# A change to a kernel

A Trainium2 kernel in raw Bass. Each change is traced through the code before it is run; then its result is given, and at the end why.

## The inputs

The reference program's inputs, by name, type and shape:

~~~text
x: float32 [8, 256, 128]
cond_8: float32 [8, 8]
L0_cond_W_base: float32 [128, 128]
L0_cond_b_base: float32 [128]
L0_cond_As: float32 [8, 16, 128]
L0_cond_Bs: float32 [8, 128, 16]
L0_ffn_ln_w: float32 [128]
L0_ffn_Wg: float32 [128, 8]
L0_ffn_bg: float32 [8]
L0_ffn_W1a: float32 [8, 128, 512]
L0_ffn_b1a: float32 [8, 512]
L0_ffn_W1b: float32 [8, 128, 512]
L0_ffn_b1b: float32 [8, 512]
L0_ffn_W2: float32 [8, 512, 128]
L0_ffn_b2: float32 [8, 128]
L1_cond_weight: float32 [8, 128, 128]
L1_cond_mask: float32 [128, 128]
L1_cond_bias: float32 [128]
L1_ffn_ln1_w: float32 [2, 128]
L1_ffn_ln1_b: float32 [2, 128]
L1_ffn_ln2_w: float32 [2, 128]
L1_ffn_ln2_b: float32 [2, 128]
L1_ffn_wq: float32 [2, 128, 128]
L1_ffn_wk: float32 [2, 128, 128]
L1_ffn_wv: float32 [2, 128, 128]
L1_ffn_wo: float32 [2, 128, 128]
L1_ffn_bq: float32 [2, 128]
L1_ffn_bk: float32 [2, 128]
L1_ffn_bv: float32 [2, 128]
L1_ffn_bo: float32 [2, 128]
L1_ffn_gate_w: float32 [2, 128, 8]
L1_ffn_gate_b: float32 [2, 8]
L1_ffn_e_w1: float32 [2, 8, 128, 512]
L1_ffn_e_b1: float32 [2, 8, 512]
L1_ffn_e_w2: float32 [2, 8, 512, 128]
L1_ffn_e_b2: float32 [2, 8, 128]
~~~

## The kernel

This version passes the check below. Parts that the changes do not touch are left out, as marked.

~~~python
from contextlib import ExitStack
import numpy as np
import concourse.bass as bass
from concourse import mybir
F32 = mybir.dt.float32
F32R = mybir.dt.float32r
BF16 = mybir.dt.bfloat16
U32 = mybir.dt.uint32
ALU = mybir.AluOpType
ACT = mybir.ActivationFunctionType
AX = mybir.AxisListType
B, S, D = 8, 256, 128
P = 128
N = B * S
NT = N // P
TPB = S // P
BLK = 512
NBLK = N // BLK
TB = BLK // P
E = 8
F = 512
FC = F // P
EC = NBLK * FC
CH = E * EC
H, HD = 16, 8
L = 2
HG = 4
NG = H // HG
SLOT = 32
LORA_SCALE = 2.0
RMS_EPS = float(np.finfo(np.float32).eps)
LN_EPS = 1e-5
ATT_SCALE = HD ** -0.5
NEG = -1e30
PARTS = 3
ROW_OF = [0, 3 * HD, 5 * HD]
MROW = 6 * HD
MROWS = 2
RING = 3
QK_LOADS = 2 * 6 + 1
SUNITS = 12
T_FREE = 3
S_FREE = 2
PROB_FREE = 2
OT_FREE = 2
BANK_FREE = 1
GEL_FREE = 4
U_FREE = 4
ACT_FREE = 4
U32_FREE = 4
def lay(items):
    table, at = {}, 0
    for name, n in items:
        table[name] = (at, at + n)
        at += n
    return table, at
COL, NCOL = lay([("ln_w", 1), ("ln1_w", L), ("ln1_b", L), ("ln2_w", L), ("ln2_b", L), ("bq", L), ("bk", L),
                 ("b1a", E * FC), ("b1b", E * FC), ("e_b1", E * FC)])
ROW, NROW = lay([("b_base", D), ("bias", D), ("bg", E), ("gate_b0", E), ("gate_b1", E), ("bv0", D), ("bv1", D),
                 ("bo0", D), ("bo1", D), ("cond", B * E), ("iota", E)])
class Signals:
    def __init__(self, sem, tag, names):
        self.all = {n: sem(f"{tag}_{n}") for n in names.split()}
    def __getattr__(self, name):
        return self.all[name]
def build(nc, xT, As, BsT, WbT, w_er, cols_in, rows_in, Wg, W1a, W1b, W2, b2, WT, maskT,
          att_in, e_w1, e_w2, e_b1s, out):
    we_dram = [nc.dram_tensor(f"we_dram{m}", [E, N], F32, kind="Internal").ap() for m in range(2)]
    qk_dram = nc.dram_tensor("qk_dram", [PARTS, 2, HD, H * S], BF16, kind="Internal").ap()
    ids_dram = nc.dram_tensor("ids_dram", [B, 2], U32, kind="Internal").ap()
    with ExitStack() as ctx:
        def sb(name, shape, dt=F32):
            return ctx.enter_context(nc.sbuf_tensor(name, shape, dt))
        def sem(name):
            return ctx.enter_context(nc.semaphore(name))
        bank = [ctx.enter_context(nc.psum_tensor(f"bank{i}", [P, BLK], F32)) for i in range(8)]
# ... lines 77 to 80 left out
        hT_hi = sb("hT_hi", [P, N], F32R)
        hT_lo = sb("hT_lo", [P, N], F32R)
        cols = sb("cols", [P, NCOL])
        rows = sb("rows", [P, NROW])
        ident = sb("ident", [P, P])
        ident_bf = sb("ident_bf", [P, P], BF16)
        mask_q = sb("mask_q", [P, 2 * P], BF16)
        mask_k = sb("mask_k", [P, 2 * P], BF16)
        weff = sb("weff", [P, B, D])
        stat = sb("stat", [P, NT, 6])
        mv = sb("mv", [P, NT, 2])
        var = sb("var", [P, NT])
        rstd = sb("rstd", [P, NT])
        half = sb("half", [P, NT])
# ... lines 95 to 110 left out
        qp = sb("qp", [P, RING, H * S], BF16)
        kp = sb("kp", [P, RING, H * S], BF16)
# ... lines 113 to 134 left out
        (prob, vaug, oT, qk32, qkr, qks, zn, zT, onorm, onT, orec, mmax, msp) = views([
            ([2, 3 * BLK], F32), ([RING, TPB, H, SLOT], F32), ([NG, S], F32), ([2, S], F32), ([2, S], F32),
            ([PARTS, 2, S], BF16), ([TPB, D], F32), ([S], F32), ([TPB, D], F32), ([S], F32), ([TPB, H], F32),
            ([TPB, H], F32), ([TPB, MROWS, H], BF16)])
# ... lines 139 to 148 left out
        def oseq_at(b):
            return oseq[:, bass.ds(b, 1)].rearrange("p a t d -> p (a t) d")
        def col(name, i=0):
            a = COL[name][0] + i
            return cols[:, a:a + 1]
        def row(name, n=P):
            a, b = ROW[name]
            return rows[0:n, a:b]
        def mid(v, n):
            return v.rearrange("p (a d) -> p a d", a=1).to_broadcast([v.shape[0], n, v.shape[1]])
        def last(v, n):
            return v.unsqueeze(2).to_broadcast([v.shape[0], v.shape[1], n])
# ... lines 161 to 164 left out
        moe = [Signals(sem, f"x{m}", "split a b act gate scaled hi lo y yT") for m in range(2)]
        PER = {}
        PER.update({n: B for n in "st ag var rstd zn zb zT_mm zT qk_mm qk v_mm v p1 r p2 p3 mhi msp mT_mm mT".split()})
        PER.update({n: SUNITS * B for n in "s_mm red t_mm exp".split()})
        PER.update({n: TPB * (B + 1) for n in "oTT rec on".split()})
        PER.update({n: B + 1 for n in "on_mm onT wo_mm z".split()})
        PER.update(vinit=3, av=NG * B, oT=2 * B, qk_st=16 * PARTS * B, qk_ld=16 * QK_LOADS * B, m_ld=16 * MROWS * B)
        att = Signals(sem, "a", " ".join(PER))
        q = Signals(sem, "q", "mean cw_in cw_mm cw b2_mm b2 a gel ug y yx t o store ids ids_ld weT weT_mm ones")
        w_ld = [sem(f"w_ld{n}") for n in range(2)]
        r_ld = [sem(f"r_ld{n}") for n in range(2)]
        q_w = [sem(f"q_w{n}") for n in range(4)]
        block = ctx.enter_context(nc.Block())
        def expert_dram(m):
            return ([W1a, W1b], W2) if m == 0 else ([e_w1[0]], e_w2[0])
        @block.sync
        def _(sp):
            for dst, src in ((xTs[:], xT), (As_sb, As), (BsT_sb, BsT), (WbT_sb, WbT), (wer, w_er)):
                sp.dma_start(dst, src).then_inc(g.ld_lora, 16)
            sp.dma_start(cols[:], cols_in).then_inc(g.ld_vec, 16)
            sp.dma_start(rows[:], rows_in.to_broadcast([P, NROW])).then_inc(g.ld_vec, 16)
            for dst, src in ((gate_sb[:], Wg), (b2_sb[:], b2), (wt, WT), (maskT_sb, maskT), (att_w[:], att_in)):
                sp.dma_start(dst, src).then_inc(g.ld_rest, 16)
            def prepare(m):
                s = prep[m]
                sp.wait_ge(s.weT, 1)
                sp.dma_start(we_dram[m].rearrange("e (t p) -> (e t) p", t=NT), weT[:]).then_inc(s.store, 16)
                sp.wait_ge(s.store, 16)
                sp.dma_start(weT8, we_dram[m]).then_inc(s.load, 16)
# ... lines 194 to 210 left out
            def attention(l):
                s = att
                def queries_keys(a, r):
                    sp.wait_ge(s.p3, l * PER["p3"] + a + 1)
                    sp.sem_inc(g.carry_sp, 1)
                    sp.wait_ge(s.qk_ld, l * PER["qk_ld"] + 16 * QK_LOADS * a)
                    sp.sem_inc(g.carry_sp, 1)
                    for n in range(PARTS):
                        sp.dma_start(qk_dram[n].rearrange("w d (h t) -> (d h) w t", h=H),
                                     qks[:, n]).then_inc(s.qk_st, 16)
                    sp.wait_ge(s.qk_st, l * PER["qk_st"] + 16 * PARTS * (a + 1))
                    sp.sem_inc(g.carry_sp, 1)
                    for i in range(PARTS):
                        n = PARTS - i
                        a0 = ROW_OF[i]
                        for w, ring in ((0, qp), (1, kp)):
                            for j in range(n):
                                part = i if w == 0 else j
                                sp.dma_start(
                                    ring[a0 + HD * j:a0 + HD * (j + 1), r, :].rearrange("d (h t) -> d h t", h=H),
                                    qk_dram[part, w].rearrange("d (h t) -> d h t", h=H)).then_inc(s.qk_ld, 16)
                    sp.dma_start(qp[MROW:MROW + MROWS, r, :], qp[2 * 32:2 * 32 + MROWS, r, :]).then_inc(s.qk_ld, 16)
                def maxima(b, r):
                    sp.wait_ge(s.mT, l * PER["mT"] + b + 1)
                    sp.sem_inc(g.carry_sp, 1)
                    dst = qp[MROW:MROW + MROWS, r, :].rearrange("r (h t) -> r h t", h=H)
                    for n in range(MROWS):
                        sp.dma_start(dst[n:n + 1], mT[n * H:(n + 1) * H, :]).then_inc(s.m_ld, 16)
                queries_keys(0, 0)
                queries_keys(1, 1)
                maxima(0, 0)
                def step(b, k, more_a, more_b):
                    if more_a:
                        sp.wait_ge(s.exp, l * PER["exp"] + T_FREE + SUNITS * b)
                        sp.sem_inc(g.carry_sp, 1)
                        queries_keys(b + 2, (k + 2) % RING)
                    if more_b:
                        maxima(b + 1, (k + 1) % RING)
# ... lines 249 to 265 left out
            def expert_loads(i, k):
                e = sp.value_load(ids[0:1, bass.ds(4 * i + k, 1)], min_val=0, max_val=E - 1)
                sp.wait_ge(q.y, 4 * i + k + 1)
                sp.sem_inc(g.carry_sp, 1)
                sp.dma_start(w1s[:, k, :], e_w1[1][bass.ds(e, 1), :, :].rearrange("a p f -> (a p) f")
                             ).then_inc(q_w[k], 16)
                sp.dma_start(w2s[:, k], second[bass.ds(e, 1)].rearrange("a p c d -> (a p) c d")
                             ).then_inc(q_w[k], 16)
                sp.dma_start(b1s[:, k, :], e_b1s[bass.ds(e, 1)].rearrange("a p c -> (a p) c")
                             ).then_inc(q_w[k], 16)
            def store(b):
                sp.wait_ge(q.o, b + 1)
                sp.sem_inc(g.carry_sp, 1)
                sp.dma_start(out[bass.ds(b, 1)].rearrange("a (t p) d -> p (a t) d", p=P), oseq_at(b)
                             ).then_inc(q.store, 16)
# ... lines 281 to 291 left out
        def _(pool):
# ... lines 293 to 296 left out
            pool.memset(half[:], -0.5).then_inc(g.masks, 1)
            pool.memset(mask_q[:], 0.0).then_inc(g.masks, 1)
            pool.memset(mask_k[:], 0.0).then_inc(g.masks, 1)
            pool.wait_ge(g.ident, 2)
            pool.tensor_copy(ident_bf[:], ident[:]).then_inc(g.ident, 1)
            pool.wait_ge(g.masks, 3)
            pool.affine_select(out=mask_q[:, P:2 * P], in_=mask_q[:, P:2 * P], compare_op=ALU.is_ge, fill=NEG,
                               base=0, pattern=[[-1, P]], channel_multiplier=1).then_inc(g.masks, 1)
            pool.affine_select(out=mask_k[:, 0:P], in_=mask_k[:, 0:P], compare_op=ALU.is_ge, fill=NEG,
                               base=0, pattern=[[1, P]], channel_multiplier=-1).then_inc(g.masks, 1)
            def power(before, after):
                pool.wait_ge(before, 1)
                pool.tensor_tensor(rstd[:], var[:], half[:], ALU.pow).then_inc(after, 1)
            power(g.ms, g.rms)
            pool.wait_ge(g.ld_rest, 16 * 5)
            pool.tensor_tensor(wt, wt, mid(maskT_sb, E), ALU.mult).then_inc(g.mixmask, 1)
            pool.memset(qp[:].bitcast(F32), 0.0).then_inc(g.pad, 1)
            pool.memset(kp[:].bitcast(F32), 0.0).then_inc(g.pad, 1)
            pool.wait_ge(g.pad, 2)
            pool.memset(kp[32:64, :, :], 1.0).then_inc(g.pad, 1)
            pool.wait_ge(g.pad, 3)
            pool.memset(z[:, 0:TPB, :], 0.0).then_inc(g.pad, 1)
# ... lines 319 to 330 left out
            def attention(l):
                s = att
                pool.wait_ge(moe[l].lo, U32_FREE + CH)
                v = vaug.rearrange("p r k h s -> p (r k h) s")
                pool.memset(v, 0.0).then_inc(s.vinit, 1)
                pool.memset(oT.rearrange("p a b -> p (a b)"), 1.0).then_inc(s.vinit, 1)
                pool.wait_ge(s.vinit, l * PER["vinit"] + 2)
                pool.memset(v[:, :, HD:HD + 1], 1.0).then_inc(s.vinit, 1)
                def norm(b):
                    pool.wait_ge(s.var, l * PER["var"] + b + 1)
                    pool.tensor_tensor(rstd[:, 0:TPB], var[:, 0:TPB], half[:, 0:TPB], ALU.pow).then_inc(s.rstd, 1)
                    pool.wait_ge(s.zn, l * PER["zn"] + b + 1)
                    zb = z[:, bass.ds(TPB * (b + 1), TPB), :]
                    pool.tensor_tensor(zb, zb, mid(row(f"bo{l}"), TPB), ALU.add).then_inc(s.zb, 1)
                norm(0)
                norm(1)
# ... lines 347 to 354 left out
        def _(act):
# ... lines 356 to 381 left out
                def nonlinear(i, kk):
                    k = 2 * EC * i + kk
                    e, c = kk // EC, kk % FC
                    act.wait_ge(s.a, k + 1)
                    if m == 0:
                        act.wait_ge(s.gate, k + 1)
                    else:
                        act.wait_ge(s.scaled, 2 * EC + k - 3)
                    act.activation(act_s[:, kk % 4, :], bank[kk % n_a][:], func,
                                   bias=bias1[:, e, 0, c:c + 1]).then_inc(s.act, 1)
                def high(i, kk):
                    k = 2 * EC * i + kk
                    act.wait_ge(s.scaled, 2 * EC + k + 1)
                    act.wait_ge(s.y, k + 1)
                    act.activation(u_hi[:, kk % U_FREE, :], u32[:, kk % U32_FREE, :], ACT.Copy).then_inc(s.hi, 1)
                def body(i, end):
                    for kk in range(2 * EC):
                        if kk + 2 < end:
                            if kk + 2 < 2 * EC:
                                nonlinear(i, kk + 2)
                            else:
                                nonlinear(i + 1, kk + 2 - 2 * EC)
                        high(i, kk)
# ... lines 405 to 411 left out
            def attention(l):
                s = att
                def norm_T(a):
                    act.wait_ge(s.zT_mm, l * PER["zT_mm"] + a + 1)
                    act.activation(zT, bank[0][:, 0:S], ACT.Identity, bias=col("ln1_b", l),
                                   scale=col("ln1_w", l)).then_inc(s.zT, 1)
                def part(a, n):
                    if n == 0:
                        act.wait_ge(s.qk, l * PER["qk"] + a + 1)
                        act.wait_ge(s.qk_st, l * PER["qk_st"] + 16 * PARTS * a)
                        act.activation(qks[:, 0], qk32, ACT.Copy).then_inc(s.p1, 1)
                    else:
                        act.wait_ge(s.r, l * PER["r"] + a + 1)
                        act.activation(qks[:, 1], qkr, ACT.Copy).then_inc(s.p2, 1)
                def exps(b, gr):
                    for t in range(3):
                        act.wait_ge(s.t_mm, l * PER["t_mm"] + SUNITS * b + 3 * gr + t + 1)
                        if t == 0:
                            act.wait_ge(s.av, l * PER["av"] + NG * b + gr + 1)
                        act.activation(prob[:, gr % 2, t * BLK:(t + 1) * BLK], bank[4 + t][:], ACT.Exp,
                                       scale=ATT_SCALE).then_inc(s.exp, 1)
                def attended(b, r):
                    act.wait_ge(s.av, l * PER["av"] + PROB_FREE + NG * b + 2 * r + 2)
                    act.wait_ge(s.oTT, l * PER["oTT"] + TPB * (b + 1))
                    act.activation(oT[:, 2 * r:2 * r + 2, :], bank[7][:].rearrange("p (g t) -> p g t", g=2),
                                   ACT.Copy).then_inc(s.oT, 1)
                def normal_T(d1):
                    act.wait_ge(s.on_mm, l * PER["on_mm"] + d1)
                    act.activation(onT, bank[0][:, 0:S], ACT.Copy).then_inc(s.onT, 1)
                def maxima_T(b):
                    act.wait_ge(s.mT_mm, l * PER["mT_mm"] + b + 1)
                    act.wait_ge(s.m_ld, l * PER["m_ld"] + 16 * MROWS * b)
                    act.activation(mT[:], bank[2][0:MROWS * H, 0:P].bitcast(BF16), ACT.Copy).then_inc(s.mT, 1)
                def step(b, more_a, more_b):
                    if more_a:
                        norm_T(b + 2)
                        part(b + 2, 0)
                    exps(b, 0)
                    if more_a:
                        part(b + 2, 1)
                    normal_T(b + 1)
                    exps(b, 1)
                    if more_b:
                        maxima_T(b + 1)
                    exps(b, 2)
                    attended(b, 0)
                    exps(b, 3)
                    attended(b, 1)
                if l == 0:
                    act.sem_inc(s.exp, T_FREE)
                    act.sem_inc(s.oT, OT_FREE)
                    act.sem_inc(s.onT, BANK_FREE)
                for a in range(2):
# ... lines 465 to 501 left out
        def _(dve):
            lines = [0]
            def line(ins):
                lines[0] += 1
                ins.then_inc(g.line, 1)
                dve.wait_ge(g.line, lines[0])
# ... lines 508 to 511 left out
            for j in range(2):
                dve.wait_ge(g.weff_mm, j + 1)
                dve.tensor_tensor(weff[:, 4 * j:4 * j + 4, :], bank[j][:].rearrange("p (b o) -> p b o", b=4),
                                  mid(WbT_sb, 4), ALU.add).then_inc(g.weff_ok, 1)
            dve.wait_ge(g.ld_vec, 32)
            for j in range(NBLK):
                dve.wait_ge(g.h0_mm, j + 1)
                dve.tensor_tensor(hn[:, TB * j:TB * (j + 1), :], bank[2 + j][:].rearrange("p (t o) -> p t o", t=TB),
                                  mid(row("b_base"), TB), ALU.add).then_inc(g.h0_ok, 1)
            dve.wait_ge(g.sq, NT)
            dve.tensor_scalar(var[:], stat[:, :, 0], 1.0 / D, RMS_EPS, ALU.mult, ALU.add).then_inc(g.ms, 1)
# ... lines 523 to 526 left out
            def layer_norm(s):
# ... lines 528 to 532 left out
                line(ins)
                dve.tensor_scalar(var[:], mv[:, :, 1], LN_EPS, None, ALU.add).then_inc(s.var, 1)
                dve.wait_ge(s.rstd, 1)
                for t in range(NT):
# ... lines 537 to 563 left out
            def prepare(m):
                s = prep[m]
                for j in range(NBLK):
                    v = slice(j * BLK, (j + 1) * BLK)
                    dve.wait_ge(s.hT, j + 1)
                    dve.tensor_copy(hT_hi[:, v], hT[:, v]).then_inc(s.hi, 1)
                    dve.wait_ge(s.hi, j + 1)
                    dve.tensor_tensor(hT_lo[:, v], hT[:, v], hT_hi[:, v].bitcast(F32), ALU.subtract
                                      ).then_inc(s.lo, 1)
                dve.wait_ge(s.logits, 1)
                route(s, P, NT, bank[2][:, 0:NT * E].rearrange("p (t e) -> p t e", t=NT),
                      row(("bg", "gate_b0")[m]))
# ... lines 576 to 585 left out
                def split(i, e, n):
                    w, low = which[min(n // 2, n_w - 1)], n % 2
                    exp = 2 * i + e
                    if n == 0:
                        dve.wait_ge(w_ld[e], 16 * (m * 3 * E // 2 + n_w * (i + 1)))
                        dve.wait_ge(s.y, EC * (exp - 1) + U_FREE) if not isinstance(exp, int) or exp > 0 else None
                        for j, name in enumerate(("b1a", "b1b") if m == 0 else ("e_b1",)):
                            dve.tensor_copy(bias1[:, e, j, :], cols[:, bass.ds(COL[name][0] + FC * exp, FC)])
                    if n // 2 >= n_w:
                        dve.sem_inc(s.split, 1)
                    elif not low:
                        dve.tensor_copy(whi[:, e, w, :], wraw[:, e, w, :]).then_inc(s.split, 1)
                    else:
                        dve.wait_ge(s.split, 12 + 6 * exp + n)
                        dve.tensor_tensor(wlo[:, e, w, :], wraw[:, e, w, :], whi[:, e, w, :].bitcast(F32),
                                          ALU.subtract).then_inc(s.split, 1)
                def gate(i, kk):
                    k = 2 * EC * i + kk
                    e, c = kk // EC, kk % FC
                    dve.wait_ge(s.b, k + 1)
                    dve.wait_ge(s.act, k + 1)
                    dve.wait_ge(s.scaled, 2 * EC + k - 1)
                    dve.scalar_tensor_tensor(out=gated[:, kk % 2, :], in0=bank[2 + kk % 2][:],
                                             scalar=bias1[:, e, 1, c:c + 1], in1=act_s[:, kk % 4, :],
                                             op0=ALU.add, op1=ALU.mult).then_inc(s.gate, 1)
                def scale(i, kk):
                    k = 2 * EC * i + kk
                    e, blk = kk // EC, kk % EC // FC
                    if kk % EC == 0:
                        dve.wait_ge(r_ld[e], 16 * (E // 2 + i + 1))
                    dve.wait_ge(s.act, k + 1)
                    dve.wait_ge(s.lo, k + 1)
                    dve.tensor_tensor(u32[:, kk % U32_FREE, :], act_s[:, kk % 4, :],
                                      wbc[:, e, blk * BLK:(blk + 1) * BLK], ALU.mult).then_inc(s.scaled, 1)
                def low(i, kk):
                    k = 2 * EC * i + kk
                    dve.wait_ge(s.hi, k + 1)
                    dve.tensor_tensor(u_lo[:, kk % U_FREE, :], u32[:, kk % U32_FREE, :],
                                      u_hi[:, kk % U_FREE, :].bitcast(F32), ALU.subtract).then_inc(s.lo, 1)
                def mix(i, n):
                    b, gg = 2 * i + n // E, n % E
                    a0 = ROW["cond"][0]
                    acc = weff[:, bass.ds(b, 1), :].rearrange("p a o -> p (a o)")
                    c = rows[:, bass.ds(a0 + E * b + gg, 1)]
                    if gg == 0:
                        dve.tensor_scalar(acc, wt[:, gg, :], c, None, ALU.mult).then_inc(g.mix, 1)
                    else:
                        dve.wait_ge(g.mix, 2 * E * i + n)
                        dve.scalar_tensor_tensor(out=acc, in0=wt[:, gg, :], scalar=c, in1=acc, op0=ALU.mult,
                                                 op1=ALU.add).then_inc(g.mix, 1)
# ... lines 636 to 673 left out
            def attention(l):
# ... lines 675 to 678 left out
                def norm(b):
                    for t in range(TPB):
                        ins = dve.bn_stats(stat[:, t, :], z[:, bass.ds(TPB * (b + 1) + t, 1), :].rearrange(
                            "p a d -> p (a d)"))
                    ins.then_inc(s.st, 1)
                    dve.wait_ge(s.st, l * PER["st"] + b + 1)
                    dve.sem_inc(g.carry_dve, 1)
                    for t in range(TPB):
                        ins = dve.bn_aggr(mv[:, t, :], stat[:, t, :])
                    ins.then_inc(s.ag, 1)
                    dve.wait_ge(s.ag, l * PER["ag"] + b + 1)
                    dve.tensor_scalar(var[:, 0:TPB], mv[:, 0:TPB, 1], LN_EPS, None, ALU.add).then_inc(s.var, 1)
                    dve.wait_ge(s.rstd, l * PER["rstd"] + b + 1)
                    dve.wait_ge(s.zT_mm, l * PER["zT_mm"] + b)
                    for t in range(TPB):
                        ins = dve.tensor_scalar(zn[:, t, :], z[:, bass.ds(TPB * (b + 1) + t, 1), :].rearrange(
                            "p a d -> p (a d)"), mv[:, t, 0:1], rstd[:, t:t + 1], ALU.subtract, ALU.mult)
                    ins.then_inc(s.zn, 1)
                def project(a, r):
                    dve.wait_ge(s.qk_mm, l * PER["qk_mm"] + a + 1)
                    dve.tensor_scalar(qk32[:, 0, :], bank[0][:, 0:S], col("bq", l), None, ALU.add)
                    dve.tensor_scalar(qk32[:, 1, :], bank[0][:, S:2 * S], col("bk", l), None, ALU.add
                                      ).then_inc(s.qk, 1)
                    dve.wait_ge(s.v_mm, l * PER["v_mm"] + a + 1)
                    for t in range(TPB):
                        ins = dve.tensor_tensor(
                            vaug[:, r, t, :, 0:HD], bank[1][:, t * P:(t + 1) * P].rearrange("p (h d) -> p h d", h=H),
                            row(f"bv{l}").rearrange("p (h d) -> p h d", h=H), ALU.add)
                    ins.then_inc(s.v, 1)
                def rest(a):
                    dve.wait_ge(s.p1, l * PER["p1"] + a + 1)
                    dve.tensor_tensor(qkr, qk32, qks[:, 0], ALU.subtract).then_inc(s.r, 1)
                def rest2(a):
                    dve.wait_ge(s.p2, l * PER["p2"] + a + 1)
                    dve.tensor_tensor(qks[:, 2], qkr, qks[:, 1], ALU.subtract).then_inc(s.p3, 1)
                def reduce(b, u):
                    dve.wait_ge(s.s_mm, l * PER["s_mm"] + SUNITS * b + u + 1)
                    n = 4 if u < 4 else 2
                    h = 4 * u if u < 4 else 2 * (u - 4)
                    dve.tensor_reduce(mmax[:, int(u >= 4), h:h + n], bank[2 + u % 2][:].rearrange(
                        "p (h k) -> p h k", h=n), AX.X, ALU.max).then_inc(s.red, 1)
                def minus_max(b):
                    dve.wait_ge(s.red, l * PER["red"] + S_FREE + SUNITS * (b + 1))
                    dve.wait_ge(s.mT_mm, l * PER["mT_mm"] + b)
                    dve.tensor_scalar(msp[:, :, 0, :], mmax, -1.0, None, ALU.mult).then_inc(s.mhi, 1)
                    dve.wait_ge(s.mhi, l * PER["mhi"] + b + 1)
                    dve.scalar_tensor_tensor(out=msp[:, :, 1, :], in0=mmax, scalar=-1.0, in1=msp[:, :, 0, :],
                                             op0=ALU.mult, op1=ALU.subtract).then_inc(s.msp, 1)
                def normalize(d1):
                    for t in range(TPB):
                        dve.wait_ge(s.oTT, l * PER["oTT"] + TPB * (d1 - 1) + t + 1)
                        v = bank[t][:].rearrange("p (h s) -> p h s", h=H)
                        dve.reciprocal(orec[:, t, :], v[:, :, HD]).then_inc(s.rec, 1)
                    for t in range(TPB):
                        v = bank[t][:].rearrange("p (h s) -> p h s", h=H)
                        dve.wait_ge(s.rec, l * PER["rec"] + TPB * (d1 - 1) + t + 1)
                        dve.tensor_tensor(onorm[:, t, :].rearrange("p (h d) -> p h d", h=H), v[:, :, 0:HD],
                                          last(orec[:, t, :], HD), ALU.mult).then_inc(s.on, 1)
                def residual(d1):
                    dve.wait_ge(s.wo_mm, l * PER["wo_mm"] + d1)
                    dve.wait_ge(s.zb, l * PER["zb"] + (B if isinstance(d1, int) and d1 > B else d1))
                    zb = z[:, bass.ds(TPB * (d1 - 1 + 1) - TPB, TPB), :]
                    dve.tensor_tensor(zb, zb, bank[1][:, 0:S].rearrange("p (t d) -> p t d", t=TPB), ALU.add
                                      ).then_inc(s.z, 1)
                def step(b, k, more_a, more_b):
                    if more_a:
                        norm(b + 2)
                    if more_b:
                        for u in range(0, 4):
                            reduce(b + 1, u)
                    if more_a:
                        if k is not None:
                            dve.wait_ge(s.av, l * PER["av"] + NG * b + PROB_FREE)
                        project(b + 2, (k + 2) % RING)
                        rest(b + 2)
                    normalize(b + 1)
                    if more_b:
                        for u in range(4, 6):
                            reduce(b + 1, u)
                    if more_a:
                        rest2(b + 2)
                    if more_b:
                        for u in range(6, SUNITS):
                            reduce(b + 1, u)
                        minus_max(b + 1)
                    residual(b + 1)
                dve.wait_ge(s.vinit, l * PER["vinit"] + 3)
                norm(0)
                project(0, 0)
                rest(0)
                rest2(0)
                norm(1)
# ... lines 771 to 797 left out
            line(dve.tensor_reduce(hmean, hT[:].rearrange("p (b t) -> p b t", b=B), AX.X, ALU.add))
            dve.tensor_scalar(hmean, hmean, 1.0 / S, None, ALU.mult).then_inc(q.mean, 1)
            dve.wait_ge(s.logits, 1)
            route(s, B, 1, bank[2][0:B, 0:E].rearrange("p (t e) -> p t e", t=1), row("gate_b1", B))
# ... lines 802 to 806 left out
            def scale6(i, k):
                n = 4 * i + k
                b = 2 * i + k // 2
                dve.wait_ge(q.gel, GEL_FREE + 2 * n + 2)
                dve.wait_ge(q.y, n + 3)
                dve.tensor_scalar(ug[:, k % 2], gel[:, k % 2], cw[:, bass.ds(b, 1), k % 2], None, ALU.mult
                                  ).then_inc(q.ug, 1)
# ... lines 814 to 828 left out
        def _(pe):
# ... lines 830 to 844 left out
            def transposes(s):
                for j in range(NBLK):
                    pe.wait_ge(s.hn, j + 1)
                    if j >= 2:
                        pe.wait_ge(s.hT, j - 1)
                    for t in range(TB):
                        mm = pe.transpose(bank[j % 2][:, t * P:(t + 1) * P], hn[:, TB * j + t, :], ident[:])
                    mm.then_inc(s.tr, 1)
            def prepare(m):
                s = prep[m]
                transposes(s)
                for t in range(NT):
                    if t % TB == 0:
                        pe.wait_ge(s.hT, t // TB + 1)
                    mm = pe.matmul(bank[2][:, t * E:(t + 1) * E], hT[:, t * P:(t + 1) * P], gate_sb[:, m, :],
                                   start=True, stop=True)
                mm.then_inc(s.logits, 1)
                pe.wait_ge(s.we, 1)
                pe.transpose(bank[3][:, 0:P], we[:].rearrange("p e t -> p (e t)"), ident[:]).then_inc(s.weT_mm, 1)
            def token_moe(m):
# ... lines 865 to 869 left out
                for j in range(NBLK):
                    pe.matmul(bank[4 + j][:], b2_sb[:, m, :], weT8[:, j * BLK:(j + 1) * BLK], start=True, stop=False,
                              skip_group_check=True)
                def three(dst, w, x, sl, start, done=None):
                    pe.matmul(dst, w[0], x[0], start=start, stop=False, skip_group_check=True)
                    pe.matmul(dst, w[0], x[1], start=False, stop=False, skip_group_check=True)
                    pe.matmul(dst, w[1], x[0], start=False, stop=True, skip_group_check=True).then_inc(done, 1)
                def first(i, kk):
                    k = 2 * EC * i + kk
# ... lines 879 to 889 left out
                def second(i, kk):
                    k = 2 * EC * i + kk
                    e, blk, c = kk // EC, kk % EC // FC, kk % FC
                    d = slice(c * D, (c + 1) * D)
                    pe.wait_ge(s.lo, U32_FREE + k + 1)
                    three(bank[4 + blk][:], (whi[:, e, 2, d], wlo[:, e, 2, d]),
                          (u_hi[:, kk % U_FREE, :], u_lo[:, kk % U_FREE, :]), None, False, s.y)
                lead = 3
                def body(i, last_pair):
                    for kk in range(2 * EC):
                        nk = kk + lead
                        if nk < 2 * EC:
                            first(i, nk)
                        elif not last_pair:
                            first(i + 1, nk - 2 * EC)
                        second(i, kk)
# ... lines 906 to 921 left out
            def attention(l):
                s = att
                pe.wait_ge(g.masks, 5)
                pe.wait_ge(g.pad, 4)
                pe.wait_ge(s.vinit, l * PER["vinit"] + 3)
                if l == 0:
                    pe.sem_inc(s.av, PROB_FREE)
                def norm_T(a):
                    pe.wait_ge(s.zn, l * PER["zn"] + a + 1)
                    for t in range(TPB):
                        mm = pe.transpose(bank[0][:, t * P:(t + 1) * P], zn[:, t, :], ident[:])
                    mm.then_inc(s.zT_mm, 1)
                def project(a):
                    pe.wait_ge(s.zT, l * PER["zT"] + a + 1)
                    pe.matmul(bank[0][:, 0:S], att_w[:, l, 0, :], zT, start=True, stop=True)
                    pe.matmul(bank[0][:, S:2 * S], att_w[:, l, 1, :], zT, start=True, stop=True).then_inc(s.qk_mm, 1)
                    for t in range(TPB):
                        mm = pe.matmul(bank[1][:, t * P:(t + 1) * P], zT[:, t * P:(t + 1) * P], att_w[:, l, 2, :],
                                       start=True, stop=True)
                    mm.then_inc(s.v_mm, 1)
                def scores(b, r, u):
                    pe.wait_ge(s.red, l * PER["red"] + SUNITS * b + u + 1)
                    if u == 0:
                        pe.wait_ge(s.qk_ld, l * PER["qk_ld"] + 16 * QK_LOADS * (b + 1))
                        pe.wait_ge(s.mT, l * PER["mT"] + b)
                    t = int(u >= 4)
                    n = 4 if u < 4 else 2
                    h0 = 4 * u if u < 4 else 2 * (u - 4)
                    keys = BLK // n
                    dst = bank[2 + u % 2]
                    pe.matmul(dst[:].rearrange("p (h k) -> p h k", h=n), ident_bf[:],
                              mid(mask_q[:, 2 * P - keys:2 * P], n), start=True, stop=False, skip_group_check=True)
                    for j in range(n):
                        h = (h0 + j) * S
                        mm = pe.matmul(dst[:, j * keys:(j + 1) * keys], qp[:, r, h + t * P:h + (t + 1) * P],
                                       kp[:, r, h:h + keys], start=False, stop=True, skip_group_check=True)
                    mm.then_inc(s.s_mm, 1)
                def scores_T(b, r, gr):
                    if gr == 0:
                        pe.wait_ge(s.m_ld, l * PER["m_ld"] + 16 * MROWS * (b + 1))
                    for t in range(3):
                        pe.wait_ge(s.exp, l * PER["exp"] + SUNITS * b + 3 * gr + t + 1)
                        n = 2 if t < 2 else 4
                        kt = int(t == 2)
                        keys, width = slice(kt * P, (kt + 1) * P), BLK // n
                        dst = bank[4 + t]
                        pe.matmul(dst[:].rearrange("p (h k) -> p h k", h=n), ident_bf[:], mid(mask_k[:, 0:width], n),
                                  start=True, stop=False, skip_group_check=True)
                        for j in range(n):
                            h = (HG * gr + (2 * t + j if t < 2 else j)) * S
                            mm = pe.matmul(dst[:, j * width:(j + 1) * width], kp[:, r, h + kt * P:h + (kt + 1) * P],
                                           qp[:, r, h + kt * P:h + S], start=False, stop=True,
                                           skip_group_check=True)
                        mm.then_inc(s.t_mm, 1)
                def attend(b, r, gr):
                    pe.wait_ge(s.exp, l * PER["exp"] + T_FREE + SUNITS * b + 3 * gr + 3)
                    pe.wait_ge(s.v, l * PER["v"] + b + 1)
                    if gr % 2 == 0:
                        pe.wait_ge(s.oT, l * PER["oT"] + OT_FREE + 2 * b + gr // 2)
                    for j in range(HG):
                        pe.matmul(bank[7][SLOT * j:SLOT * (j + 1), (gr % 2) * S:(gr % 2 + 1) * S],
                                  vaug[:, r, 0, HG * gr + j, :], prob[:, gr % 2, j * S:(j + 1) * S], start=True,
                                  stop=False, skip_group_check=True)
                    for j in range(HG):
                        mm = pe.matmul(bank[7][SLOT * j:SLOT * (j + 1), (gr % 2) * S + P:(gr % 2 + 1) * S],
                                       vaug[:, r, 1, HG * gr + j, :],
                                       prob[:, gr % 2, 2 * BLK + j * P:2 * BLK + (j + 1) * P], start=False, stop=True,
                                       skip_group_check=True)
                    mm.then_inc(s.av, 1)
                def attended_T(d1, n_a):
                    pe.wait_ge(s.oT, l * PER["oT"] + OT_FREE + 2 * (d1 - 1))
                    pe.wait_ge(s.onT, l * PER["onT"] + BANK_FREE + d1 - 1)
                    pe.wait_ge(s.z, l * PER["z"] + BANK_FREE + d1 - 1)
                    pe.wait_ge(s.qk, l * PER["qk"] + n_a)
                    pe.wait_ge(s.v, l * PER["v"] + n_a)
                    for t in range(TPB):
                        for gr in range(NG):
                            mm = pe.transpose(bank[t][:, gr * P:(gr + 1) * P], oT[:, gr, t * P:(t + 1) * P], ident[:])
                        mm.then_inc(s.oTT, 1)
                def normal_T(d1):
                    pe.wait_ge(s.on, l * PER["on"] + TPB * d1)
                    for t in range(TPB):
                        mm = pe.transpose(bank[0][:, t * P:(t + 1) * P], onorm[:, t, :], ident[:])
                    mm.then_inc(s.on_mm, 1)
                def output(d1):
                    pe.wait_ge(s.onT, l * PER["onT"] + BANK_FREE + d1)
                    for t in range(TPB):
                        mm = pe.matmul(bank[1][:, t * P:(t + 1) * P], onT[:, t * P:(t + 1) * P], att_w[:, l, 3, :],
                                       start=True, stop=True)
                    mm.then_inc(s.wo_mm, 1)
                def maxima_T(b):
                    pe.wait_ge(s.msp, l * PER["msp"] + b + 1)
                    for t in range(TPB):
                        mm = pe.transpose(bank[2][0:MROWS * H, 0:P].bitcast(BF16)[:, t * P:(t + 1) * P],
                                          msp[:, t].rearrange("p r h -> p (r h)"), ident_bf[:])
                    mm.then_inc(s.mT_mm, 1)
                def step(b, k, more_a, more_b):
                    r, r1 = k % RING, (k + 1) % RING
                    if more_b:
                        scores(b + 1, r1, 0)
                        scores(b + 1, r1, 1)
                    if more_a:
                        pe.wait_ge(s.onT, l * PER["onT"] + BANK_FREE + b)
                        norm_T(b + 2)
                    if more_b:
                        scores(b + 1, r1, 2)
                        scores(b + 1, r1, 3)
                    if more_a:
                        pe.wait_ge(s.z, l * PER["z"] + BANK_FREE + b)
                        project(b + 2)
                    scores_T(b, r, 0)
                    attended_T(b + 1, b + 3 if more_a else B)
                    if more_b:
                        for u in range(4, 8):
                            scores(b + 1, r1, u)
                    scores_T(b, r, 1)
                    normal_T(b + 1)
                    attend(b, r, 0)
                    if more_b:
                        for u in range(8, SUNITS):
                            scores(b + 1, r1, u)
                        maxima_T(b + 1)
                    output(b + 1)
                    scores_T(b, r, 2)
                    attend(b, r, 1)
                    scores_T(b, r, 3)
                    attend(b, r, 2)
                    attend(b, r, 3)
                for a in range(2):
                    norm_T(a)
                    project(a)
                for u in range(SUNITS):
                    scores(0, 0, u)
                maxima_T(0)
# ... lines 1056 to 1087 left out
            def first6(i, k):
                n = 4 * i + k
                pe.wait_ge(q_w[k], 48 * (i + 1))
                pe.wait_ge(q.gel, GEL_FREE + 2 * n - 2)
                tok = hT[:, bass.ds(S * (2 * i + k // 2), S)]
                for c in range(FC):
                    mm = pe.matmul(bank[2 * (k % 2) + c // 2][:, (c % 2) * S:(c % 2 + 1) * S],
                                   w1s[:, k, c * P:(c + 1) * P], tok, start=True, stop=True)
                    if c % 2:
                        mm.then_inc(q.a, 1)
            def second6(i, k):
                n = 4 * i + k
                pe.wait_ge(q.ug, n + 3)
                for c in range(FC):
                    mm = pe.matmul(bank[4 + k // 2][:, 0:S], w2s[:, k, c, :], ug[:, k % 2, c, :],
                                   start=(k % 2 == 0 and c == 0), stop=(k % 2 == 1 and c == FC - 1))
                mm.then_inc(q.y, 1)
# ... lines 1105 to 1121 left out
def kernel(x, cond_8, L0_cond_W_base, L0_cond_b_base, L0_cond_As, L0_cond_Bs, L0_ffn_ln_w, L0_ffn_Wg, L0_ffn_bg,
# ... lines 1123 to 1130 left out
    def npa(a):
        return _np.asarray(a)
    def dim_major(w):
        w = npa(w)
        return w.reshape(w.shape[:-1] + (H, HD)).swapaxes(-1, -2).reshape(w.shape)
    def chunks(b):
        return npa(b).reshape(-1, P).T
# ... lines 1138 to 1163 left out
    for name, a in arrays.items():
        a = _np.ascontiguousarray(a)
        feeds[f"in_{name}"] = a
        args.append(nc.dram_tensor(f"in_{name}", a.shape, _mybir.dt.from_np(a.dtype), kind="ExternalInput").ap())
    args.append(nc.dram_tensor("out_0", (B, S, D), F32, kind="ExternalOutput").ap())
# ... lines 1169 to 1172 left out
~~~

## The check

Each version is built for the chip and then run in the instruction-level simulator with its race detector on. The run must end, and the outputs must be finite and agree with the reference within bounds. A version can fail by a data race, a semaphore race, a deadlock, NaN or inf, wrong values, a read of memory that it has not written, or a refusal by the build. The simulator fills memory that was never written with NaN and refuses most reads of bytes that still belong to an earlier tile.

## Change 1, to the kernel above

~~~diff
--- before.py
+++ after.py
@@ -37,7 +37,7 @@
 MROW = 6 * HD
 MROWS = 2
 RING = 3
-QK_LOADS = 2 * 6 + 1
+QK_LOADS = 2 * PARTS + 1
 SUNITS = 12
 T_FREE = 3
 S_FREE = 2
@@ -84,8 +84,8 @@
         rows = sb("rows", [P, NROW])
         ident = sb("ident", [P, P])
         ident_bf = sb("ident_bf", [P, P], BF16)
-        mask_q = sb("mask_q", [P, 2 * P], BF16)
-        mask_k = sb("mask_k", [P, 2 * P], BF16)
+        mask_q = sb("mask_q", [P, P], BF16)
+        mask_k = sb("mask_k", [P, P], BF16)
         weff = sb("weff", [P, B, D])
         stat = sb("stat", [P, NT, 6])
         mv = sb("mv", [P, NT, 2])
@@ -168,7 +168,7 @@
         PER.update({n: SUNITS * B for n in "s_mm red t_mm exp".split()})
         PER.update({n: TPB * (B + 1) for n in "oTT rec on".split()})
         PER.update({n: B + 1 for n in "on_mm onT wo_mm z".split()})
-        PER.update(vinit=3, av=NG * B, oT=2 * B, qk_st=16 * PARTS * B, qk_ld=16 * QK_LOADS * B, m_ld=16 * MROWS * B)
+        PER.update(vinit=3, av=NG * B, oT=2 * B, qk_st=16 * B, qk_ld=16 * QK_LOADS * B, m_ld=16 * MROWS * B)
         att = Signals(sem, "a", " ".join(PER))
         q = Signals(sem, "q", "mean cw_in cw_mm cw b2_mm b2 a gel ug y yx t o store ids ids_ld weT weT_mm ones")
         w_ld = [sem(f"w_ld{n}") for n in range(2)]
@@ -215,20 +215,15 @@
                     sp.sem_inc(g.carry_sp, 1)
                     sp.wait_ge(s.qk_ld, l * PER["qk_ld"] + 16 * QK_LOADS * a)
                     sp.sem_inc(g.carry_sp, 1)
-                    for n in range(PARTS):
-                        sp.dma_start(qk_dram[n].rearrange("w d (h t) -> (d h) w t", h=H),
-                                     qks[:, n]).then_inc(s.qk_st, 16)
-                    sp.wait_ge(s.qk_st, l * PER["qk_st"] + 16 * PARTS * (a + 1))
+                    sp.dma_start(qk_dram.rearrange("n w d (h t) -> (d h) n w t", h=H), qks).then_inc(s.qk_st, 16)
+                    sp.wait_ge(s.qk_st, l * PER["qk_st"] + 16 * (a + 1))
                     sp.sem_inc(g.carry_sp, 1)
                     for i in range(PARTS):
                         n = PARTS - i
-                        a0 = ROW_OF[i]
-                        for w, ring in ((0, qp), (1, kp)):
-                            for j in range(n):
-                                part = i if w == 0 else j
-                                sp.dma_start(
-                                    ring[a0 + HD * j:a0 + HD * (j + 1), r, :].rearrange("d (h t) -> d h t", h=H),
-                                    qk_dram[part, w].rearrange("d (h t) -> d h t", h=H)).then_inc(s.qk_ld, 16)
+                        to = slice(ROW_OF[i], ROW_OF[i] + HD * n)
+                        part = qk_dram[i, 0].rearrange("(a d) x -> a d x", a=1).to_broadcast([n, HD, H * S])
+                        sp.dma_start(qp[to, r, :], part).then_inc(s.qk_ld, 16)
+                        sp.dma_start(kp[to, r, :], qk_dram[0:n, 1]).then_inc(s.qk_ld, 16)
                     sp.dma_start(qp[MROW:MROW + MROWS, r, :], qp[2 * 32:2 * 32 + MROWS, r, :]).then_inc(s.qk_ld, 16)
                 def maxima(b, r):
                     sp.wait_ge(s.mT, l * PER["mT"] + b + 1)
@@ -300,9 +295,9 @@
             pool.wait_ge(g.ident, 2)
             pool.tensor_copy(ident_bf[:], ident[:]).then_inc(g.ident, 1)
             pool.wait_ge(g.masks, 3)
-            pool.affine_select(out=mask_q[:, P:2 * P], in_=mask_q[:, P:2 * P], compare_op=ALU.is_ge, fill=NEG,
+            pool.affine_select(out=mask_q[:], in_=mask_q[:], compare_op=ALU.is_ge, fill=NEG,
                                base=0, pattern=[[-1, P]], channel_multiplier=1).then_inc(g.masks, 1)
-            pool.affine_select(out=mask_k[:, 0:P], in_=mask_k[:, 0:P], compare_op=ALU.is_ge, fill=NEG,
+            pool.affine_select(out=mask_k[:], in_=mask_k[:], compare_op=ALU.is_ge, fill=NEG,
                                base=0, pattern=[[1, P]], channel_multiplier=-1).then_inc(g.masks, 1)
             def power(before, after):
                 pool.wait_ge(before, 1)
@@ -418,7 +413,7 @@
                 def part(a, n):
                     if n == 0:
                         act.wait_ge(s.qk, l * PER["qk"] + a + 1)
-                        act.wait_ge(s.qk_st, l * PER["qk_st"] + 16 * PARTS * a)
+                        act.wait_ge(s.qk_st, l * PER["qk_st"] + 16 * a)
                         act.activation(qks[:, 0], qk32, ACT.Copy).then_inc(s.p1, 1)
                     else:
                         act.wait_ge(s.r, l * PER["r"] + a + 1)
@@ -445,17 +440,18 @@
                 def step(b, more_a, more_b):
                     if more_a:
                         norm_T(b + 2)
-                        part(b + 2, 0)
                     exps(b, 0)
                     if more_a:
+                        part(b + 2, 0)
+                    exps(b, 1)
+                    if more_a:
                         part(b + 2, 1)
+                    exps(b, 2)
                     normal_T(b + 1)
-                    exps(b, 1)
+                    attended(b, 0)
+                    exps(b, 3)
                     if more_b:
                         maxima_T(b + 1)
-                    exps(b, 2)
-                    attended(b, 0)
-                    exps(b, 3)
                     attended(b, 1)
                 if l == 0:
                     act.sem_inc(s.exp, T_FREE)
@@ -744,24 +740,26 @@
                     if more_a:
                         norm(b + 2)
                     if more_b:
-                        for u in range(0, 4):
+                        for u in range(4):
                             reduce(b + 1, u)
                     if more_a:
-                        if k is not None:
-                            dve.wait_ge(s.av, l * PER["av"] + NG * b + PROB_FREE)
+                        dve.wait_ge(s.av, l * PER["av"] + NG * b + PROB_FREE)
                         project(b + 2, (k + 2) % RING)
                         rest(b + 2)
+                    if more_b:
+                        reduce(b + 1, 4)
+                        reduce(b + 1, 5)
+                    if more_a:
+                        rest2(b + 2)
                     normalize(b + 1)
                     if more_b:
-                        for u in range(4, 6):
+                        for u in range(6, 10):
                             reduce(b + 1, u)
-                    if more_a:
-                        rest2(b + 2)
+                    residual(b + 1)
                     if more_b:
-                        for u in range(6, SUNITS):
-                            reduce(b + 1, u)
+                        reduce(b + 1, 10)
+                        reduce(b + 1, 11)
                         minus_max(b + 1)
-                    residual(b + 1)
                 dve.wait_ge(s.vinit, l * PER["vinit"] + 3)
                 norm(0)
                 project(0, 0)
@@ -949,13 +947,12 @@
                     h0 = 4 * u if u < 4 else 2 * (u - 4)
                     keys = BLK // n
                     dst = bank[2 + u % 2]
-                    pe.matmul(dst[:].rearrange("p (h k) -> p h k", h=n), ident_bf[:],
-                              mid(mask_q[:, 2 * P - keys:2 * P], n), start=True, stop=False, skip_group_check=True)
                     for j in range(n):
                         h = (h0 + j) * S
-                        mm = pe.matmul(dst[:, j * keys:(j + 1) * keys], qp[:, r, h + t * P:h + (t + 1) * P],
-                                       kp[:, r, h:h + keys], start=False, stop=True, skip_group_check=True)
-                    mm.then_inc(s.s_mm, 1)
+                        pe.matmul(dst[:, j * keys:(j + 1) * keys], qp[:, r, h + t * P:h + (t + 1) * P],
+                                  kp[:, r, h:h + keys], start=(j == 0), stop=False, skip_group_check=True)
+                    pe.matmul(dst[:].rearrange("p (h k) -> p h k", h=n)[:, :, keys - P:keys], ident_bf[:],
+                              mid(mask_q[:], n), start=False, stop=True, skip_group_check=True).then_inc(s.s_mm, 1)
                 def scores_T(b, r, gr):
                     if gr == 0:
                         pe.wait_ge(s.m_ld, l * PER["m_ld"] + 16 * MROWS * (b + 1))
@@ -965,14 +962,12 @@
                         kt = int(t == 2)
                         keys, width = slice(kt * P, (kt + 1) * P), BLK // n
                         dst = bank[4 + t]
-                        pe.matmul(dst[:].rearrange("p (h k) -> p h k", h=n), ident_bf[:], mid(mask_k[:, 0:width], n),
-                                  start=True, stop=False, skip_group_check=True)
                         for j in range(n):
                             h = (HG * gr + (2 * t + j if t < 2 else j)) * S
-                            mm = pe.matmul(dst[:, j * width:(j + 1) * width], kp[:, r, h + kt * P:h + (kt + 1) * P],
-                                           qp[:, r, h + kt * P:h + S], start=False, stop=True,
-                                           skip_group_check=True)
-                        mm.then_inc(s.t_mm, 1)
+                            pe.matmul(dst[:, j * width:(j + 1) * width], kp[:, r, h + kt * P:h + (kt + 1) * P],
+                                      qp[:, r, h + kt * P:h + S], start=(j == 0), stop=False, skip_group_check=True)
+                        pe.matmul(dst[:].rearrange("p (h k) -> p h k", h=n)[:, :, 0:P], ident_bf[:], mid(mask_k[:], n),
+                                  start=False, stop=True, skip_group_check=True).then_inc(s.t_mm, 1)
                 def attend(b, r, gr):
                     pe.wait_ge(s.exp, l * PER["exp"] + T_FREE + SUNITS * b + 3 * gr + 3)
                     pe.wait_ge(s.v, l * PER["v"] + b + 1)
@@ -1017,35 +1012,34 @@
                     mm.then_inc(s.mT_mm, 1)
                 def step(b, k, more_a, more_b):
                     r, r1 = k % RING, (k + 1) % RING
-                    if more_b:
-                        scores(b + 1, r1, 0)
-                        scores(b + 1, r1, 1)
+                    def maxima_scores(u):
+                        if more_b:
+                            scores(b + 1, r1, u)
+                            scores(b + 1, r1, u + 1)
+                    maxima_scores(0)
                     if more_a:
                         pe.wait_ge(s.onT, l * PER["onT"] + BANK_FREE + b)
                         norm_T(b + 2)
-                    if more_b:
-                        scores(b + 1, r1, 2)
-                        scores(b + 1, r1, 3)
+                    scores_T(b, r, 0)
+                    maxima_scores(2)
                     if more_a:
                         pe.wait_ge(s.z, l * PER["z"] + BANK_FREE + b)
                         project(b + 2)
-                    scores_T(b, r, 0)
+                    scores_T(b, r, 1)
+                    maxima_scores(4)
                     attended_T(b + 1, b + 3 if more_a else B)
-                    if more_b:
-                        for u in range(4, 8):
-                            scores(b + 1, r1, u)
-                    scores_T(b, r, 1)
+                    attend(b, r, 0)
+                    maxima_scores(6)
+                    scores_T(b, r, 2)
                     normal_T(b + 1)
-                    attend(b, r, 0)
-                    if more_b:
-                        for u in range(8, SUNITS):
-                            scores(b + 1, r1, u)
-                        maxima_T(b + 1)
+                    maxima_scores(8)
+                    attend(b, r, 1)
                     output(b + 1)
-                    scores_T(b, r, 2)
-                    attend(b, r, 1)
+                    maxima_scores(10)
                     scores_T(b, r, 3)
                     attend(b, r, 2)
+                    if more_b:
+                        maxima_T(b + 1)
                     attend(b, r, 3)
                 for a in range(2):
                     norm_T(a)
~~~

### Trace

1. Hunks in order.
- `QK_LOADS` goes from 13 to 2·3+1 = 7.
- `mask_q` and `mask_k` shrink to [128,128].
- `PER["qk_st"]` becomes 16·B.
- SP `queries_keys`: one store of `qks`; six loads into `qp`/`kp`, the q side with a broadcast source.
- Pool `affine_select` covers the whole masks.
- ACT `part` waits `qk_st` ≥ 16·a.
- ACT `step` is reordered (banks 0, 2, 4–7).
- DVE `step` is reordered; the `av` wait becomes unconditional.
- PE `scores`/`scores_T`: heads first with `start=(j == 0)`, the mask last on a strided output.
- PE `step` is reordered; `maxima_T` moves late.

2. DMA counts. Each `queries_keys` issues 3·2 loads plus the row copy, 7 DMAs and 112 increments, equal to 16·`QK_LOADS`. One store gives 16, matching `16 * (a + 1)` and ACT's `16 * a`. Rows: i=0 covers 0–23, i=1 covers 24–39, i=2 covers 40–47, which ends below `MROW` = 48. `qp` gets part i repeated n times and `kp` gets parts 0..n−1, the pairing of the old `part = i if w == 0 else j`. The broadcast lies on the source, which the Trainium skill's "DMA: Bandwidth & Descriptors" permits. The store view `(d h) n w t` has strides: d = H·S, h = S, so `(d h)` merges at step S, and n, w merge as well. Element counts agree: 128×3×2×256 on both sides. The q and k loads have a 2-D SBUF destination against a 3-D DRAM source with equal element counts; whether the builder accepts this shape pairing is a residual risk.

3. PSUM bits. The j=0 matmul with `start=True` clears the bits of the whole bank on all four quadrants (M=128). Later heads find clear bits on disjoint columns and overwrite. The mask matmul adds on columns whose bits are set, as the Trainium skill's "PSUM — Partial Sum Buffer" describes. For u<4, keys=128 and columns 0:128 per head are masked. For u≥4, keys=256 and columns 128:256 are masked, the old non-zero half. In `scores_T` columns 0:128 per head match the old `mask_k[:, 0:P]`. Values are preserved.

4. Deadlock walk, middle step b, PE order against ACT and DVE.
- PE sc0, sc1, then `norm_T(b+2)` needs `zn` from DVE `norm`, first in its step. PE `scores_T(b,0)` needs `m_ld`(b), from ACT `maxima_T(b)` of the previous step, and ACT's exps of the previous step.
- sc2, sc3 need reduce 0, 1, which follow `norm`. `project` needs ACT `norm_T`, first in ACT's step, and `z` from the previous residual.
- `scores_T(b,1)` needs exps(b,0), ACT's second item. sc4, sc5 need reduce 2, 3.
- `attended_T` needs `qk`, `v` ≥ b+3 from DVE `project`, which waits `av` ≥ 4b+2, met by the previous step. For b=0 this is the `PROB_FREE` seed of 2.
- `attend(b,0)` needs exps(b,0). sc6, sc7 need reduce 4, 5, behind `rest`, which needs ACT `part(0)`, which needs DVE `project` and `qk_st`(b+1). All are available.
- `scores_T(b,2)` needs exps(b,1), right after `part(0)`.
- PE `normal_T` needs DVE `normalize`, behind `rest2`, which needs `part(1)`, after exps(b,1). Met.
- sc8, sc9 need reduce 6, 7, after `normalize`. `attend(b,1)` needs exps(b,1).
- `output` needs ACT `normal_T`, behind exps(b,2). That waits `av` ≥ 4b+3, i.e. `attend(b,0)`, already issued.
- sc10, sc11 need reduce 8, 9, before `residual`. `residual` needs `output`, issued earlier.
- `scores_T(b,3)` needs exps(b,2). ACT `attended(b,0)` needs `av` ≥ 4b+4, `attend(b,1)`. `attend(b,2)` needs `oT` ≥ 2+2b+1, that copy. exps(b,3) needs `av` ≥ 4b+4.
- PE `maxima_T` needs `msp` after reduce 11. ACT `maxima_T` follows exps(b,3). `attend(b,3)` needs only exps(b,3). No cycle appears; the last steps only drop items.

5. Banks 0 and 1. Bank 0 sequence: `norm_T` transposes, guarded by `onT` of the previous step, which followed PE `normal_T` and so `normalize`. `project` is guarded by `zT`, `attended_T` by `qk`, PE `normal_T` by `on` ≥ 2·d1, which covers both `normalize` reads. Bank 1: `project` waits `z`, `attended_T` waits `v`, and `output` follows `normal_T` on PE. Each writer keeps its guard.

6. Bank 2. PE `maxima_T(b+1)` waits `msp`, which follows `red` ≥ 2+12(b+2), reduce 11 of sequence b+1. Does the next sc0 overwrite bank 2 before ACT copies it? `pe.wait_ge(s.mT, ... + b)` with argument b+2 requires `maxima_T(b+1)`, count b+2. Closed by that line. `mmax` rewritten by reduce 0 of the next step: that reduce waits on sc0, which follows `mT`, `mT_mm` and `msp`. Previously `residual` sat between; the chain orders it without it.

7. `qks`, `qk32`, `qkr`. DVE `project(b+2)` overwrites `qk32` after `rest(b+1)` read it; `rest2(b+1)` waited `p2`, which ACT raised after waiting `r`. `part(0)` waits `qk_st` for the store of the previous sequence. `rest` writing `qkr` waits `p1`, which follows that store and so `p3`. Closed.

8. `oT`, `onorm`, `onT`, `orec`. ACT `attended(b,0)` waits `oTT` ≥ 2(b+1), this step's transposes. `normalize` rewriting `onorm` waits `oTT`, issued after PE's previous `normal_T`; matmuls complete in order. ACT `normal_T` rewriting `onT` waits `on_mm`, after the previous `output`. Bank 7: `attend(b,0)` waits `oT` ≥ 2+2b, the previous `attended(b-1,1)`.

9. Ring slot (k+2)%3, last used by sequence b−1. SP waits `exp` ≥ 3+12b, all exps of b−1, so `scores_T(b-1,3)` has finished. `vaug` slot: `av` ≥ 4b+2 means `attend(b-1,3)` finished. The row copy reads `qp` rows 64–65, zero pad that no load writes. `maxima` writes rows 48–49 after `mT`, which follows scores that waited `qk_ld`.

10. Shared DMA semaphores. Can `qk_ld` loads of a+1 meet PE's wait for a? SP itself waits `qk_ld` ≥ 112·a before issuing set a, so no overlap. `m_ld`: ACT waits 32·b before raising `mT`(b), which gates SP's next loads. `qk_st`: SP waits for each store before going on.

11. `z`. `residual(b+1)` updates block b with `zb` waited; `norm(b+2)` reads block b+3. Disjoint, with order within DVE kept by `zb`. `zn` is guarded by `zT_mm`; `zT` rewrite follows `zT_mm`, after the previous `project` on PE.

12. The epilogues and loop drivers of attention, and parts of the ACT and DVE prologues, are left out.

13. Forecast. No deadlock, race or wrong value follows from the printed lines. The riskiest new access is PE's late `maxima_T` into bank 2, closed by `pe.wait_ge(s.mT, l * PER["mT"] + b)`. A build refusal of the reshaped DMAs or the strided matmul output is the remaining possibility. A pass is expected.

Verdict before the run: it passes the check (chance of passing: 77 in 100).

### Result

The version passed the check.

## Why change 1 passed

A near version produced NaN or inf:

~~~text
NonfiniteError: dt.float32@bank4_set:[[512, 128], [1, 512]]_acted has 89 nonfinite elements, 0.13580322265625%
~~~

From that version to this one (the hunks that bear on the fault; 4 others are left out):

~~~diff
--- before.py
+++ after.py
@@ -956,5 +951,5 @@
                         h = (h0 + j) * S
                         pe.matmul(dst[:, j * keys:(j + 1) * keys], qp[:, r, h + t * P:h + (t + 1) * P],
-                                  kp[:, r, h:h + keys], start=True, stop=False, skip_group_check=True)
+                                  kp[:, r, h:h + keys], start=(j == 0), stop=False, skip_group_check=True)
                     pe.matmul(dst[:].rearrange("p (h k) -> p h k", h=n)[:, :, keys - P:keys], ident_bf[:],
                               mid(mask_q[:], n), start=False, stop=True, skip_group_check=True).then_inc(s.s_mm, 1)
@@ -971,5 +966,5 @@
                             h = (HG * gr + (2 * t + j if t < 2 else j)) * S
                             pe.matmul(dst[:, j * width:(j + 1) * width], kp[:, r, h + kt * P:h + (kt + 1) * P],
-                                      qp[:, r, h + kt * P:h + S], start=True, stop=False, skip_group_check=True)
+                                      qp[:, r, h + kt * P:h + S], start=(j == 0), stop=False, skip_group_check=True)
                         pe.matmul(dst[:].rearrange("p (h k) -> p h k", h=n)[:, :, 0:P], ident_bf[:], mid(mask_k[:], n),
                                   start=False, stop=True, skip_group_check=True).then_inc(s.t_mm, 1)
~~~

The weakest place is the new order inside `scores` and `scores_T`: the heads are written first and the mask is added last with `start=False`. It holds through `start=(j == 0)`. The Trainium skill's "PSUM — Partial Sum Buffer" states that a first matmul clears the written-bits of the whole 2 KiB bank on its quadrants, and that a later matmul adds where the bit is set and overwrites where it is clear. Here only head 0 clears the bank, the other heads overwrite their own columns and set their bits, and the mask adds to all of them.

The near version has `start=True` on every head, so each head clears the bits of those before it. The mask matmul then adds only for the last head and overwrites the masked 128 columns of the others with 0 or `NEG`. In `scores` with u<4 these are all of a head's columns, so the maximum becomes 0. With u≥4 it misses keys 128–255. In `scores_T` with t<2, columns 128:256 of the first head survive, and the last head survives whole. In `bank[4]` (t = 0) that last head is head 4·gr+1, which is not the last of its four in `scores` with u<4, so its columns 0:128 are offset by a maximum of 0 and `ACT.Exp` likely overflows there. The other surviving columns keep a maximum that covers their keys. That matches the message, which names `bank4` after an activation, with 89 of 128×512 elements non-finite.

The trace in hindsight. Step 3 decided it: it followed the written-bits through `start=(j == 0)`, the flag in which the hunks above differ, and the trailing mask matmul. Step 13 nevertheless named the late `maxima_T` into bank 2 as riskiest, while the near version broke on the `start` flags. The result settles the open doubts of steps 2 and 13: the build accepts the broadcast loads, the merged store and the strided mask output. Step 4's last trips rested on left-out loop drivers, as step 12 noted; the seed of `av` is printed. Behaviour on a chip is not run.

To carry over. When several matmuls write disjoint columns of one PSUM bank on the same quadrants and a later `start=False` matmul adds across them, check that only the first one issued carries `start=True`. A second start on those quadrants clears the bits of the earlier columns, and the add then overwrites them.
